# Cross-trip semaphore waits at the starts of the four stage loops, on the tensor and scalar engines

A Trainium2 kernel in raw Bass, reviewed for correctness before it was run.

## The reference

~~~python
import numpy as np
import jax
import jax.numpy as jnp
def _softmax(x, axis=-1):
    return jax.nn.softmax(x, axis=axis)
def _gelu(x):
    return jax.nn.gelu(x, approximate=True)
def _silu(x):
    return jax.nn.silu(x)
def _sigmoid(x):
    return jax.nn.sigmoid(x)
def _layernorm(x, axis=-1, eps=1e-05):
    m = jnp.mean(x, axis=axis, keepdims=True)
    v = jnp.var(x, axis=axis, keepdims=True)
    return (x - m) / jnp.sqrt(v + eps)
def _scatter_add(tgt, idx, src, axis=0):
    return tgt.at[idx].add(src)
def _segment_sum(src, seg, n):
    return jax.ops.segment_sum(src, seg, n)
kernel_name = 'mk_adaln_d2_jaxref_r8_fe2360'
def setup_inputs(seed: int=0):
    np.random.seed(seed)
    _w = jnp.asarray
    def _L0_attn_setup():
        import jax, jax.numpy as jnp
        import numpy as np
        DIM = 128
        NUM_HEADS = 16
        HEAD_DIM = DIM // NUM_HEADS
        key = jax.random.key(seed)
        k1, k2, k3, k4 = jax.random.split(key, 4)
        x = jax.random.normal(k1, (4, 512, DIM), dtype=jnp.float32)
        w_qkv = jax.random.normal(k2, (3 * DIM, DIM), dtype=jnp.float32) * (1.0 / np.sqrt(DIM))
        w_proj = jax.random.normal(k3, (DIM, DIM), dtype=jnp.float32) * (1.0 / np.sqrt(DIM))
        b_proj = jax.random.normal(k4, (DIM,), dtype=jnp.float32) * 0.01
        return {'x': x, 'w_qkv': w_qkv, 'w_proj': w_proj, 'b_proj': b_proj}
    _L0_attn_in = _L0_attn_setup()
    def _L0_ffn_setup():
        import jax, jax.numpy as jnp
        import numpy as np
        B, N, D, E, MULT = (4, 256, 128, 8, 4)
        F = D * MULT
        def _top2_gate(xn, Wg):
            logits = jnp.einsum('bnd,ed->bne', xn, Wg)
            probs = jax.nn.softmax(logits, axis=-1)
            top1 = jnp.argmax(probs, axis=-1)
            t1v = jnp.take_along_axis(probs, top1[..., None], axis=-1)[..., 0]
            masked = jnp.where(jax.nn.one_hot(top1, probs.shape[-1], dtype=bool), -jnp.inf, probs)
            top2 = jnp.argmax(masked, axis=-1)
            t2v = jnp.take_along_axis(masked, top2[..., None], axis=-1)[..., 0]
            denom = t1v + t2v + 1e-09
            combine = jnp.stack([t1v / denom, t2v / denom], axis=-1)
            idx = jnp.stack([top1, top2], axis=-1)
            return (combine, idx)
        key = jax.random.key(seed)
        ks = jax.random.split(key, 8)
        s_in = 1.0 / np.sqrt(D)
        s_hid = 1.0 / np.sqrt(F)
        return {'x': jax.random.normal(ks[0], (B, N, D), dtype=jnp.float32), 'gamma': jnp.ones((D,), dtype=jnp.float32), 'beta': jnp.zeros((D,), dtype=jnp.float32), 'Wg': jax.random.normal(ks[1], (E, D), dtype=jnp.float32) * s_in, 'W1': jax.random.normal(ks[2], (E, D, F), dtype=jnp.float32) * s_in, 'b1': jax.random.normal(ks[3], (E, F), dtype=jnp.float32) * 0.01, 'W2': jax.random.normal(ks[4], (E, F, D), dtype=jnp.float32) * s_hid, 'b2': jax.random.normal(ks[5], (E, D), dtype=jnp.float32) * 0.01}
    _L0_ffn_in = _L0_ffn_setup()
    _L0_c = _w((lambda *s: np.random.randn(*s).astype(np.float32) * 0.05)(8, 128))
    _L0_wmod = _w((lambda *s: np.random.randn(*s).astype(np.float32) * 0.05)(128, 6 * 128) * 128 ** (-0.5))
    def _L1_attn_setup():
        import jax, jax.numpy as jnp
        import numpy as np
        H = 8
        LN_EPS = 1e-05
        key = jax.random.key(seed)
        ks = jax.random.split(key, 4)
        B, S, D = (4, 256, 128)
        x = jax.random.normal(ks[0], (B, S, D), dtype=jnp.float32)
        sc = 1.0 / np.sqrt(D)
        Wq = jax.random.normal(ks[1], (D, D), dtype=jnp.float32) * sc
        Wk = jax.random.normal(ks[2], (D, D), dtype=jnp.float32) * sc
        Wv = jax.random.normal(ks[3], (D, D * H), dtype=jnp.float32) * sc
        return {'x': x, 'Wq': Wq, 'bq': jnp.zeros((D,), jnp.float32), 'Wk': Wk, 'bk': jnp.zeros((D,), jnp.float32), 'Wv': Wv, 'bv': jnp.zeros((D * H,), jnp.float32), 'gamma': jnp.ones((D,), jnp.float32), 'beta': jnp.zeros((D,), jnp.float32)}
    _L1_attn_in = _L1_attn_setup()
    def _L1_ffn_setup():
        import jax, jax.numpy as jnp
        import numpy as np
        B, S, H, E = (2, 1024, 128, 8)
        SCALE = 0.5
        key = jax.random.key(seed)
        k1, k2 = jax.random.split(key)
        x = jax.random.normal(k1, (B, S, H), dtype=jnp.float32)
        gate_w = jax.random.normal(k2, (E, H), dtype=jnp.float32) * 0.02
        coeff = SCALE * (1.0 + 0.05 * jnp.arange(E, dtype=jnp.float32))
        expert_w = coeff[:, None, None] * jnp.eye(H, dtype=jnp.float32)
        return {'x': x, 'gate_w': gate_w, 'expert_w': expert_w}
    _L1_ffn_in = _L1_ffn_setup()
    _L1_c = _w((lambda *s: np.random.randn(*s).astype(np.float32) * 0.05)(8, 128))
    _L1_wmod = _w((lambda *s: np.random.randn(*s).astype(np.float32) * 0.05)(128, 6 * 128) * 128 ** (-0.5))
    _d = {'L0_attn_x': _L0_attn_in['x'], 'L0_attn_w_qkv': _L0_attn_in['w_qkv'], 'L0_attn_w_proj': _L0_attn_in['w_proj'], 'L0_attn_b_proj': _L0_attn_in['b_proj'], 'L0_ffn_gamma': _L0_ffn_in['gamma'], 'L0_ffn_beta': _L0_ffn_in['beta'], 'L0_ffn_Wg': _L0_ffn_in['Wg'], 'L0_ffn_W1': _L0_ffn_in['W1'], 'L0_ffn_b1': _L0_ffn_in['b1'], 'L0_ffn_W2': _L0_ffn_in['W2'], 'L0_ffn_b2': _L0_ffn_in['b2'], 'L0_c': _L0_c, 'L0_wmod': _L0_wmod, 'L1_attn_Wq': _L1_attn_in['Wq'], 'L1_attn_bq': _L1_attn_in['bq'], 'L1_attn_Wk': _L1_attn_in['Wk'], 'L1_attn_bk': _L1_attn_in['bk'], 'L1_attn_Wv': _L1_attn_in['Wv'], 'L1_attn_bv': _L1_attn_in['bv'], 'L1_attn_gamma': _L1_attn_in['gamma'], 'L1_attn_beta': _L1_attn_in['beta'], 'L1_ffn_gate_w': _L1_ffn_in['gate_w'], 'L1_ffn_expert_w': _L1_ffn_in['expert_w'], 'L1_c': _L1_c, 'L1_wmod': _L1_wmod}
    _x0 = _d['L0_attn_x']
    _d['L0_attn_x'] = jax.random.normal(jax.random.fold_in(jax.random.key(seed), 1), (8, 512, 128), dtype=_x0.dtype)
    del _x0
    return _d
def reference(L0_attn_x, L0_attn_w_qkv, L0_attn_w_proj, L0_attn_b_proj, L0_ffn_gamma, L0_ffn_beta, L0_ffn_Wg, L0_ffn_W1, L0_ffn_b1, L0_ffn_W2, L0_ffn_b2, L0_c, L0_wmod, L1_attn_Wq, L1_attn_bq, L1_attn_Wk, L1_attn_bk, L1_attn_Wv, L1_attn_bv, L1_attn_gamma, L1_attn_beta, L1_ffn_gate_w, L1_ffn_expert_w, L1_c, L1_wmod):
    def _L0_attn_ref(x, w_qkv, w_proj, b_proj):
        import jax, jax.numpy as jnp
        import numpy as np
        DIM = 128
        NUM_HEADS = 16
        HEAD_DIM = DIM // NUM_HEADS
        B, N, C = x.shape
        H, D = (NUM_HEADS, C // NUM_HEADS)
        qkv = (x @ w_qkv.T).reshape(B, N, 3, H, D).transpose(2, 0, 3, 1, 4)
        q, k, v = (qkv[0], qkv[1], qkv[2])
        q = jax.nn.elu(q) + 1.0
        k = jax.nn.elu(k) + 1.0
        kv = jnp.einsum('bhnd,bhne->bhde', k, v)
        num = jnp.einsum('bhnd,bhde->bhne', q, kv)
        z = 1.0 / (jnp.einsum('bhnd,bhd->bhn', q, k.sum(axis=2)) + 1e-06)
        out = num * z[..., None]
        out = out.transpose(0, 2, 1, 3).reshape(B, N, C)
        return out @ w_proj.T + b_proj
    def _L0_ffn_ref(x, gamma, beta, Wg, W1, b1, W2, b2):
        import jax, jax.numpy as jnp
        import numpy as np
        B, N, D, E, MULT = (4, 256, 128, 8, 4)
        F = D * MULT
        def _top2_gate(xn, Wg):
            logits = jnp.einsum('bnd,ed->bne', xn, Wg)
            probs = jax.nn.softmax(logits, axis=-1)
            top1 = jnp.argmax(probs, axis=-1)
            t1v = jnp.take_along_axis(probs, top1[..., None], axis=-1)[..., 0]
            masked = jnp.where(jax.nn.one_hot(top1, probs.shape[-1], dtype=bool), -jnp.inf, probs)
            top2 = jnp.argmax(masked, axis=-1)
            t2v = jnp.take_along_axis(masked, top2[..., None], axis=-1)[..., 0]
            denom = t1v + t2v + 1e-09
            combine = jnp.stack([t1v / denom, t2v / denom], axis=-1)
            idx = jnp.stack([top1, top2], axis=-1)
            return (combine, idx)
        residual = x
        mu = jnp.mean(x, axis=-1, keepdims=True)
        var = jnp.mean(jnp.square(x - mu), axis=-1, keepdims=True)
        xn = (x - mu) / jnp.sqrt(var + 1e-05) * gamma + beta
        combine, idx = _top2_gate(xn, Wg)
        n_expert = Wg.shape[0]
        onehot = jax.nn.one_hot(idx, n_expert, dtype=x.dtype)
        gates = jnp.einsum('bns,bnse->ebn', combine, onehot)
        def body(acc, params):
            w1, b1e, w2, b2e, g = params
            h = jax.nn.gelu(jnp.einsum('bnd,df->bnf', xn, w1) + b1e, approximate=True)
            y = jnp.einsum('bnf,fd->bnd', h, w2) + b2e
            return (acc + g[..., None] * y, None)
        out, _ = jax.lax.scan(body, jnp.zeros_like(x), (W1, b1, W2, b2, gates))
        return residual + out
    def _L1_attn_ref(x, Wq, bq, Wk, bk, Wv, bv, gamma, beta):
        import jax, jax.numpy as jnp
        import numpy as np
        H = 8
        LN_EPS = 1e-05
        B, S, D = x.shape
        dk = D // H
        mu = jnp.mean(x, axis=-1, keepdims=True)
        var = jnp.mean(jnp.square(x - mu), axis=-1, keepdims=True)
        xn = (x - mu) * jax.lax.rsqrt(var + LN_EPS) * gamma + beta
        q = (xn @ Wq + bq).reshape(B, S, H, dk).transpose(0, 2, 1, 3)
        k = (xn @ Wk + bk).reshape(B, S, H, dk).transpose(0, 2, 1, 3)
        v = (xn @ Wv + bv).reshape(B, S, H, D).transpose(0, 2, 1, 3)
        scores = jnp.einsum('bhsd,bhtd->bhst', q, k) / jnp.sqrt(jnp.asarray(dk, x.dtype))
        p = jax.nn.softmax(scores, axis=-1)
        att = jnp.einsum('bhst,bhtd->bhsd', p, v)
        out = att.reshape(S, B, D, H).sum(axis=-1).reshape(B, S, D)
        return out
    def _L1_ffn_ref(x, gate_w, expert_w):
        import jax, jax.numpy as jnp
        import numpy as np
        B, S, H, E = (2, 1024, 128, 8)
        SCALE = 0.5
        scores = jnp.einsum('bsh,eh->bse', x, gate_w)
        chosen = jnp.argmax(scores, axis=-1)
        onehot = jax.nn.one_hot(chosen, gate_w.shape[0], dtype=x.dtype)
        expert_out = jnp.einsum('bsh,efh->bsef', x, expert_w)
        return x + jnp.einsum('bsef,bse->bsf', expert_out, onehot)
    x = L0_attn_x
    mod = (_silu(L0_c) @ L0_wmod).reshape(L0_c.shape[0], 6, 1, -1)
    sa, ca, ga, sb, cb, gb = (mod[:, 0], mod[:, 1], mod[:, 2], mod[:, 3], mod[:, 4], mod[:, 5])
    ga = (2 * (ga >= 0) - 1) * jnp.maximum(jnp.abs(ga), 0.25)
    gb = (2 * (gb >= 0) - 1) * jnp.maximum(jnp.abs(gb), 0.25)
    h = _layernorm(x, axis=-1) * (1 + ca) + sa
    x = x + ga * _L0_attn_ref(h, L0_attn_w_qkv, L0_attn_w_proj, L0_attn_b_proj)
    h = _layernorm(x, axis=-1) * (1 + cb) + sb
    x = x + gb * _L0_ffn_ref(h, L0_ffn_gamma, L0_ffn_beta, L0_ffn_Wg, L0_ffn_W1, L0_ffn_b1, L0_ffn_W2, L0_ffn_b2)
    mod = (_silu(L1_c) @ L1_wmod).reshape(L1_c.shape[0], 6, 1, -1)
    sa, ca, ga, sb, cb, gb = (mod[:, 0], mod[:, 1], mod[:, 2], mod[:, 3], mod[:, 4], mod[:, 5])
    ga = (2 * (ga >= 0) - 1) * jnp.maximum(jnp.abs(ga), 0.25)
    gb = (2 * (gb >= 0) - 1) * jnp.maximum(jnp.abs(gb), 0.25)
    h = _layernorm(x, axis=-1) * (1 + ca) + sa
    x = x + ga * _L1_attn_ref(h, L1_attn_Wq, L1_attn_bq, L1_attn_Wk, L1_attn_bk, L1_attn_Wv, L1_attn_bv, L1_attn_gamma, L1_attn_beta)
    h = _layernorm(x, axis=-1) * (1 + cb) + sb
    x = x + gb * _L1_ffn_ref(h, L1_ffn_gate_w, L1_ffn_expert_w)
    return x
_drawn_inputs = setup_inputs
def setup_inputs(seed=0):
    import zlib
    import numpy as np
    out = dict(_drawn_inputs(seed))
    spreads = {'L0_ffn_gamma': (1.0, 0.2),
     'L0_ffn_beta': (0.0, 0.1),
     'L1_attn_bq': (0.0, 0.767),
     'L1_attn_bk': (0.0, 2.0),
     'L1_attn_bv': (0.0, 0.1),
     'L1_attn_gamma': (1.0, 0.2),
     'L1_attn_beta': (0.0, 0.1)}
    factors = {'L0_attn_w_qkv': 3.203,
     'L0_attn_w_proj': 3.242,
     'L0_attn_b_proj': 8.0,
     'L0_ffn_b1': 44.099,
     'L0_ffn_b2': 29.5,
     'L1_ffn_gate_w': 19.97}
    for name, (base, spread) in spreads.items():
        noise = np.random.default_rng([zlib.crc32(name.encode()), seed]).standard_normal(out[name].shape)
        drawn = base * np.exp(spread * noise) if base else spread * noise
        out[name] = jnp.asarray(drawn.astype(out[name].dtype))
    for name, factor in factors.items():
        out[name] = (out[name] * factor).astype(out[name].dtype)
    return out
~~~

## The kernel before

This version passed the check below.

Parts that the change does not touch are left out, as marked.

~~~python
import concourse.bass as bass
from concourse import mybir
from contextlib import ExitStack
f32 = mybir.dt.float32
bf16 = mybir.dt.bfloat16
ALU = mybir.AluOpType
ACT = mybir.ActivationFunctionType
AX = mybir.AxisListType
P = 128
B, S, D = 8, 512, 128
PAIRS = B // 2
NT = 2 * S // P
QL = S // NT
NC = S // P
EPS = 1e-5
E = 8
F = 512
FC = F // P
H0, DH0 = 16, 8
H1, DH1 = 8, 16
KX = DH0 * H0 + H0
NTERM = 6
KS = NTERM * DH1
KM = KS + 3
STEPS = {"A": 11, "B": 29, "C": 48, "D": 56, "PA": 7, "PB": 14, "PC": 14, "PD": 7}
class Own:
# ... lines 27 to 37 left out
    def wait(self):
        if self.i is None:
            self.eng.wait_ge(self.sem, self.base + self.n)
        else:
            self.eng.wait_ge(self.sem, self.i * self.per + (self.base + self.n))
    def link(self, ins):
        self.count(ins)
        self.wait()
def build(nc, io, out):
    ctx = ExitStack()
    with ctx:
        ctx.enter_context(nc.allow_non_contiguous_dma(reason="small weights, laid out by columns once"))
        def sb(name, shape, dt=f32):
            return ctx.enter_context(nc.sbuf_tensor(name, shape, dt))
        def sem(name):
            return ctx.enter_context(nc.semaphore(name))
        X = sb("X", [P, PAIRS * NT, D])
# ... lines 55 to 94 left out
        PS = ctx.enter_context(nc.psum_tensor("PS", [P, 8, 512], f32))
# ... lines 96 to 113 left out
        s_silu, s_mod, s_modc, s_wT, s_wTc, s_wx = (sem(n) for n in (
            "silu_exp", "mod_in_psum", "mod_copied", "weights_transposed", "weights_copied", "weights_in_place"))
        a_h, a_tr, a_hT, a_q, a_kv, a_act, a_phi, a_kvx, a_kvb, a_num, a_o, a_oT, a_oTs, a_pr = (
            sem("a_" + n) for n in ("h", "tr", "hT", "q", "kv", "act", "phi", "kvx", "kvb", "num", "o", "oT", "oTs",
                                    "proj"))
        b_z, b_tr, b_xT, b_lg, b_l, b_e, b_g, b_gT, b_gTs, b_b2, b_mm, b_ge, b_y, b_ac = (
            sem("b_" + n) for n in ("z", "tr", "xT", "logits", "shifted", "exp", "gates", "gT", "gTs",
                                    "b2", "hidden", "gelu", "y", "acc"))
        c_z, c_tr, c_xT, c_qkv, c_sp, c_tk, c_tks, c_tq, c_tqs, c_s1, c_mx, c_mxs, c_tm, c_tms = (
            sem("c_" + n) for n in ("z", "tr", "xT", "qkv", "split", "kT", "kTs", "qT", "qTs", "scores", "max",
                                    "maxsplit", "qmT", "qmTs"))
        c_s2, c_p, c_pv, c_ot, c_fT, c_y, c_x = (
            sem("c_" + n) for n in ("scoresT", "probs", "pv", "out", "outT", "y", "x"))
        d_h, d_tr, d_hT, d_lg, d_mm, d_sel, d_x, d_out = (
            sem("d_" + n) for n in ("h", "tr", "hT", "logits", "expert", "selected", "x", "out"))
        def stats_and_normalise(v, own, src, dst, turn, done=None):
# ... lines 130 to 136 left out
            if done is None:
                own.link(last)
            else:
                last.then_inc(done, 1)
        def moments(p, own, turn):
# ... lines 142 to 151 left out
        NORMS = {"A": 1, "B": 2, "C": 2, "D": 1}
        NB = {"A": 0}
# ... lines 154 to 190 left out
        a2b = a2.bitcast(bf16)
        qst = a2b[:, 0:NC * H1 * 100].rearrange("p (c h k) -> p c h k", c=NC, h=H1)
        kst = a2b[:, 3200:6400].rearrange("p (c h k) -> p c h k", c=NC, h=H1)
        w1f = W1[:, :, :].rearrange("p e f -> p (e f)")
        w2f = W2[:, :, :, :].rearrange("p e c d -> p (e c d)")
        kT = w2f[:, 2048:4096].bitcast(bf16).rearrange("p (h n) -> p h n", h=H1)
        qT = sb("qT", [P, 2, S], bf16)
        qmT = sb("qmT", [P, 2, S], bf16)
        qkv = w1f[:, 0:2048].rearrange("p (b c t d) -> p b c t d", b=2, c=NC, t=2)
        vv = w1f[:, 2048:4096].rearrange("p (b c h k) -> p b c h k", b=2, c=NC, h=H1)
        OT = w2f[:, 0:2048].rearrange("p (g r b q) -> p g r b q", g=2, r=8, b=2)
        mxs = sb("mxs", [P, NC, H1])
        rs1 = sb("rs1", [P, NC * H1 * DH1])
        mr1 = sb("mr1", [P, NC * H1])
        rd1 = sb("rd1", [P, 8, 4])
        def psb(b):
            return bank(b).bitcast(bf16)
        def stage_c_scalar(a):
            with a.Fori(0, PAIRS) as i:
                for j in range(2):
                    a.wait_ge(c_tr, i * 2 + (j + 1))
                    nc.scalar.activation(
                        xT[:, :].rearrange("p (b t q) -> p b t q", b=2, t=NT)[:, :, 4 * j:4 * j + 4, :],
                        bank(j).rearrange("p (t b q) -> p b t q", t=4, b=2), ACT.Identity,
                        bias=bet1[:, :], scale=gam1[:, :]).then_inc(c_xT, 1)
                for bb in range(2):
                    for h in range(H1):
                        n = bb * H1 + h
                        a.wait_ge(c_tk, i * 16 + (n + 1))
                        nc.scalar.copy(kT[0:KM, h, :], psb(0)[0:KM, 0:512]).then_inc(c_tks, 1)
                        a.wait_ge(c_tq, i * 16 + (n + 1))
                        nc.scalar.copy(qT[0:KS, h % 2, :], psb(1)[0:KS, 0:512]).then_inc(c_tqs, 1)
                    for g in range(2):
                        m = bb * 2 + g
                        for hh in range(4):
                            n = bb * H1 + 4 * g + hh
                            a.wait_ge(c_tm, i * 16 + (n + 1))
                            nc.scalar.copy(qmT[0:KM, hh % 2, :], psb(hh % 2)[0:KM, 0:512]).then_inc(c_tms, 1)
                            if hh == 0:
                                a.wait_ge(c_pv, i * 4 + max(m - 1, 0))
                            for c2 in range(2):
                                a.wait_ge(c_s2, i * 32 + (2 * n + c2 + 1))
                                nc.scalar.activation(
                                    probs[:, g, hh, 2 * c2:2 * c2 + 2, :].rearrange("p c n -> p (c n)"),
                                    bank(2 + 2 * c2, 2), ACT.Exp, scale=DH1 ** -0.5).then_inc(c_p, 1)
                        a.wait_ge(c_pv, i * 4 + (m + 1))
                        nc.scalar.copy(OT[:, g, :, bb, :], bank(6).rearrange("p (q r) -> p r q", r=8)).then_inc(c_ot, 1)
        def stack(v, own, dst, src, first, second, third, done=None):
            s4 = src.rearrange("p c (h k) -> p c h k", h=H1)
            r = rs1[:, :].rearrange("p (c h k) -> p c h k", c=NC, h=H1)
            def blk(n):
                return dst[:, :, :, DH1 * n:DH1 * n + DH1]
            s0, n0, t0 = first
            for j in range(n0):
                own.count(nc.vector.tensor_copy(blk(s0 + j * t0), s4))
            own.wait()
            own.link(nc.vector.tensor_tensor(r, s4, blk(s0), ALU.subtract))
            s1, n1, t1 = second
            for j in range(n1):
                own.count(nc.vector.tensor_copy(blk(s1 + j * t1), r))
            own.wait()
            last = nc.vector.tensor_tensor(blk(third), r, blk(s1), ALU.subtract)
            if done is None:
                own.link(last)
            else:
                last.then_inc(done, 1)
        @block.sync
        def _(eng):
            eng.dma_start(cT[:, 0, :], io["L0_c"].rearrange("b d -> d b")).then_inc(ld["c"], 16)
            eng.dma_start(cT[:, 1, :], io["L1_c"].rearrange("b d -> d b")).then_inc(ld["c"], 16)
            eng.dma_start(wmod[:, 0, :], io["L0_wmod"]).then_inc(ld["mod"], 16)
            eng.dma_start(wmod[:, 1, :], io["L1_wmod"]).then_inc(ld["mod"], 16)
            for b in range(B):
                eng.dma_start(X[QL * (b % 2):QL * (b % 2 + 1), NT * (b // 2):NT * (b // 2 + 1), :],
                              io["L0_attn_x"][b].rearrange("(h q) d -> q h d", q=QL)).then_inc(ld["x"], 16)
            for k, t in (("L1_attn_bq", 0), ("L1_attn_bk", 1)):
                eng.dma_start(bqkv1[:, t, :], io[k].unsqueeze(0).broadcast_to([P, D])).then_inc(ld["v"], 16)
            eng.dma_start(a1[:, 8 * D:16 * D], io["L1_attn_bv"].unsqueeze(0).broadcast_to([P, 8 * D]))\
# ... lines 269 to 282 left out
        def _(p):
# ... lines 284 to 301 left out
            for c0, cols in ((0, [[-DH0, H0], [0, DH0]]), (D, [[-DH0, H0]])):
                part = blockmask[:, c0:c0 + (D if c0 == 0 else H0)]
                own.wait()
                own.count(nc.gpsimd.affine_select(out=part, in_=part, compare_op=ALU.is_ge, fill=0.0, base=0,
# ... lines 306 to 320 left out
        def _(a):
# ... lines 322 to 326 left out
            a.dma_start(gateT[:, :], io["L1_ffn_gate_w"].rearrange("e d -> d e")).then_inc(ld["wg"], 16)
            for t, k in ((gam0, "L0_ffn_gamma"), (bet0, "L0_ffn_beta"), (gam1, "L1_attn_gamma"), (bet1, "L1_attn_beta")):
                a.dma_start(t[:, :], io[k].unsqueeze(1)).then_inc(ld["wg"], 16)
            a.dma_start(wqkv1[:, 0, :], io["L1_attn_Wq"]).then_inc(ld["w1"], 16)
            a.dma_start(wqkv1[:, 1, :], io["L1_attn_Wk"]).then_inc(ld["w1"], 16)
            a.wait_ge(ld["c"], 32)
            nc.scalar.activation(cs[:, :, :], cT[:, :, :], ACT.Exp, scale=-1.0).then_inc(s_silu, 1)
            for n in range(2 * PAIRS):
                a.wait_ge(s_mod, n + 1)
                nc.scalar.copy(modb[:, n // PAIRS, n % PAIRS, :, :].rearrange("p j d -> p (j d)"),
                               PSf[:, 1024 * (n % 2):1024 * (n % 2) + 6 * D]).then_inc(s_modc, 1)
            a.wait_ge(s_wT, 1)
            nc.scalar.copy(wqkvT[:, :, :].rearrange("p t d -> p (t d)"), bank(4)[:, 0:3 * D]).then_inc(s_wTc, 1)
            nc.scalar.copy(wprojT[:, :], bank(4)[:, 3 * D:4 * D]).then_inc(s_wTc, 1)
            nc.scalar.copy(expT[:, :, :].rearrange("p e d -> p (e d)"), bank(5, 2)).then_inc(s_wTc, 1)
            with a.Fori(0, PAIRS) as i:
                for j in range(2):
                    a.wait_ge(a_tr, i * 2 + (j + 1))
                    nc.scalar.copy(xT[:, :].rearrange("p (b t q) -> p b t q", b=2, t=NT)[:, :, 4 * j:4 * j + 4, :],
                                   bank(j).rearrange("p (t b q) -> p b t q", t=4, b=2)).then_inc(a_hT, 1)
                for bb in range(2):
                    a.wait_ge(a_q, i * 2 + (bb + 1))
                    sl = slice(S * bb, S * bb + S)
                    nc.scalar.activation(hq_e[:, sl], bank(2 + bb), ACT.Exp)
                    nc.scalar.activation(hq_r[:, sl], bank(2 + bb), ACT.Relu).then_inc(a_act, 1)
                for bb in range(2):
                    a.wait_ge(a_kv, i * 2 + (bb + 1))
                    kv = bank(4 + 2 * bb, 2).rearrange("p (c n) -> p c n", c=NC)
                    nc.scalar.activation(k_e[:, bb], kv[:, :, 0:D], ACT.Exp)
                    nc.scalar.activation(k_r[:, bb], kv[:, :, 0:D], ACT.Relu)
                    nc.scalar.copy(vx[:, bb, :, 0:D], kv[:, :, D:2 * D]).then_inc(a_act, 1)
                for bb in range(2):
                    a.wait_ge(a_oT, i * 2 + (bb + 1))
                    nc.scalar.copy(oaT.rearrange("p (t b q) -> p b t q", b=2, t=NT)[:, bb],
                                   bank(bb).rearrange("p (t q) -> p t q", t=NT)).then_inc(a_oTs, 1)
            with a.Fori(0, PAIRS) as i:
                for j in range(2):
                    a.wait_ge(b_tr, i * 2 + (j + 1))
                    if j == 0:
                        a.wait_ge(b_mm, i * 64)
                    nc.scalar.activation(xT[:, 512 * j:512 * j + 512], bank(j), ACT.Identity,
                                         bias=bet0[:, :], scale=gam0[:, :]).then_inc(b_xT, 1)
                a.wait_ge(b_l, i + 1)
                nc.scalar.activation(gw["p"], gw["l"], ACT.Exp).then_inc(b_e, 1)
                for n in range(2 * E):
                    for fc in range(FC):
                        a.wait_ge(b_mm, i * 64 + (4 * n + fc + 1))
                        if fc == 0 and n >= 2:
                            a.wait_ge(b_y, i * 16 + (n - 1))
                        elif fc == 0:
                            a.wait_ge(b_y, i * 16)
                        nc.scalar.activation(hid[:, n % 2, fc, :], bank(4 + fc), ACT.Gelu_apprx_tanh,
                                             bias=b1c[:, n % E, fc:fc + 1]).then_inc(b_ge, 1)
            stage_c_scalar(a)
            with a.Fori(0, PAIRS) as i:
                for j in range(2):
                    a.wait_ge(d_tr, i * 2 + (j + 1))
                    nc.scalar.copy(xT[:, 512 * j:512 * j + 512], bank(j)).then_inc(d_hT, 1)
        @block.vector
        def _(v):
            own = Own(v, own_v)
            v.wait_ge(s_silu, 1)
            own.link(nc.vector.tensor_scalar(cs[:, :, :], cs[:, :, :], 1.0, None, ALU.add))
            own.link(nc.vector.reciprocal(cs[:, :, :], cs[:, :, :]))
            own.link(nc.vector.tensor_tensor(cs[:, :, :], cs[:, :, :], cT[:, :, :], ALU.mult))
            v.wait_ge(consts, 1)
            nc.vector.tensor_copy(cwide[:, :, :, :].rearrange("p l b q -> p (l b) q"),
                                  cs[:, :, :].rearrange("p l b -> p (l b)").unsqueeze(2).broadcast_to([P, 2 * B, QL]))\
                .then_inc(s_wx, 1)
            v.wait_ge(ld["v"], 64)
            own.count(nc.vector.tensor_reduce(wqkv1[:, 2, :], wv_raw, axis=AX.X, op=ALU.add))
            own.link(nc.vector.tensor_reduce(bqkv1[:, 2, :], bv_raw, axis=AX.X, op=ALU.add))
            v.wait_ge(s_modc, 2 * PAIRS)
            for j in (1, 4):
                mj = modb[:, :, :, j, :].rearrange("p l r d -> p (l r) d")
                own.count(nc.vector.tensor_scalar(mj, mj, 1.0, None, ALU.add))
            sgn = Zb[:, :, :]
            mag = Hb[:, :, :]
            for j in (2, 5):
                mj = modb[:, :, :, j, :].rearrange("p l r d -> p (l r) d")
                own.link(nc.vector.tensor_scalar(sgn, mj, 0.0, 2.0, ALU.is_ge, ALU.mult))
                own.link(nc.vector.tensor_scalar(mag, mj, -1.0, None, ALU.mult))
                own.link(nc.vector.tensor_tensor(mag, mag, mj, ALU.max))
                own.link(nc.vector.tensor_scalar(mag, mag, 0.25, None, ALU.max))
                own.link(nc.vector.scalar_tensor_tensor(out=mj, in0=sgn, scalar=-1.0, in1=mag, op0=ALU.add, op1=ALU.mult))
            v.wait_ge(ld["bc"], 16)
            own.link(nc.vector.tensor_tensor(gbias[:, :, :], modb[:, 0, :, 2, :],
                                             bproj[:, :].unsqueeze(1).broadcast_to([P, PAIRS, D]), ALU.mult))
            own.link(nc.vector.memset(vx[:, :, :, D:132], 1.0))
            v.wait_ge(ld["x"], 16 * B)
            with v.Fori(0, PAIRS) as i:
# ... lines 418 to 437 left out
                for bb in range(2):
# ... lines 439 to 442 left out
                    for c in range(NC):
                        last = nc.vector.tensor_tensor(
                            oa[:, bb, c].rearrange("p (h e) -> p h e", h=H0),
                            num[:, c, 0:D].rearrange("p (h e) -> p h e", h=H0),
                            rden[:, bb, c].unsqueeze(2).broadcast_to([P, H0, DH0]), ALU.mult)
                    last.then_inc(a_o, 1)
                v.wait_ge(a_pr, i + 1)
                own.link(nc.vector.tensor_tensor(Zb[:, :, :], bank(2, 2).rearrange("p (t d) -> p t d", t=NT),
# ... lines 451 to 453 left out
            with v.Fori(0, PAIRS) as i:
# ... lines 455 to 464 left out
                lg = bank(2)[:, 0:NT * E].rearrange("p (t e) -> p t e", t=NT)
                own.link(nc.vector.tensor_reduce(g["m"], lg, axis=AX.X, op=ALU.max))
                nc.vector.tensor_tensor(g["l"], lg, over_experts(g["m"]), ALU.subtract).then_inc(b_l, 1)
                v.wait_ge(b_e, i + 1)
# ... lines 469 to 471 left out
                def first_of_largest(p, t, oh):
                    own.link(nc.vector.tensor_reduce(g[t], g[p], axis=AX.X, op=ALU.max))
                    own.link(nc.vector.tensor_tensor(g["w"], g[p], over_experts(g[t]), ALU.is_ge))
                    own.link(nc.vector.tensor_tensor(g["w"], g["w"], prio_b, ALU.mult))
                    own.link(nc.vector.tensor_reduce(g["m1"], g["w"], axis=AX.X, op=ALU.max))
                    own.link(nc.vector.tensor_tensor(g[oh], g["w"], over_experts(g["m1"]), ALU.is_equal))
                first_of_largest("p", "t1", "oh1")
# ... lines 479 to 493 left out
                for n in range(2 * E):
                    v.wait_ge(b_y, i * 16 + (n + 1))
                    for t in range(4):
                        tt = 4 * (n // E) + t
                        last = nc.vector.scalar_tensor_tensor(
                            out=acc[:, tt, :], in0=bank(2 + n % 2)[:, D * t:D * t + D],
                            scalar=g["g"][:, tt, n % E:n % E + 1], in1=acc[:, tt, :], op0=ALU.mult, op1=ALU.add)
                    last.then_inc(b_ac, 1)
                    v.wait_ge(b_ac, i * 16 + (n + 1))
                own.link(nc.vector.tensor_tensor(acc, acc, modrow(0, i, 5), ALU.mult))
                own.link(nc.vector.tensor_tensor(xt, xt, acc, ALU.add))
# ... lines 505 to 509 left out
            with v.Fori(0, PAIRS) as i:
# ... lines 511 to 516 left out
                for bb in range(2):
# ... lines 518 to 528 left out
                    for h in range(H1):
                        for c in range(NC):
                            n = (bb * H1 + h) * NC + c
                            v.wait_ge(c_s1, i * 64 + (n + 1))
                            nc.vector.tensor_reduce(mxs[:, c, h:h + 1], bank(2 + n % 4), axis=AX.X, op=ALU.max)\
                                .then_inc(c_mx, 1)
                    v.wait_ge(c_mx, i * 64 + 32 * (bb + 1))
                    mq = qst[:, :, :, KS:KM]
                    mr = mr1[:, :].rearrange("p (c h) -> p c h", c=NC)
# ... lines 538 to 542 left out
                for g in range(2):
                    v.wait_ge(c_fT, i * 2 + (g + 1))
                    t = bank(2 + 2 * g, 2).rearrange("p (r h k) -> p r h k", r=8, h=4)
                    own.link(nc.vector.reciprocal(rd1[:, :, :], t[:, :, :, DH1]))
                    for hh in range(4):
                        last = nc.vector.tensor_tensor(
                            Zb[:, 4 * g + hh, :].rearrange("p (r k) -> p r k", r=8), t[:, :, hh, 0:DH1],
                            rd1[:, :, hh].unsqueeze(2).broadcast_to([P, 8, DH1]), ALU.mult)
                    own.link(last)
                own.link(nc.vector.tensor_tensor(Zb[:, :, :], Zb[:, :, :], modrow(1, i, 2), ALU.mult))
# ... lines 553 to 555 left out
            with v.Fori(0, PAIRS) as i:
# ... lines 557 to 564 left out
                lg = bank(2)[:, 0:NT * E].rearrange("p (t e) -> p t e", t=NT)
                own.link(nc.vector.tensor_reduce(g["m"], lg, axis=AX.X, op=ALU.max))
                own.link(nc.vector.tensor_tensor(g["w"], lg, over_experts(g["m"]), ALU.is_ge))
                own.link(nc.vector.tensor_tensor(g["w"], g["w"], prio_b, ALU.mult))
                own.link(nc.vector.tensor_reduce(g["m1"], g["w"], axis=AX.X, op=ALU.max))
                own.link(nc.vector.tensor_tensor(g["oh1"], g["w"], over_experts(g["m1"]), ALU.is_equal))
                for t in range(NT):
                    for e2 in range(2):
                        n = 2 * t + e2
                        v.wait_ge(d_mm, i * 16 + (n + 1))
                        for e in range(4 * e2, 4 * e2 + 4):
                            pick = nc.vector.scalar_tensor_tensor(
                                out=Hb[:, t, :], in0=bank(4 + n % 4)[:, D * (e % 4):D * (e % 4) + D],
                                scalar=g["oh1"][:, t, e:e + 1], in1=Hb[:, t, :], op0=ALU.mult, op1=ALU.add)
                            if e % 4 < 3:
                                own.link(pick)
                        pick.then_inc(d_sel, 1)
                        v.wait_ge(d_sel, i * 16 + (n + 1))
                own.link(nc.vector.tensor_tensor(Hb[:, :, :], Hb[:, :, :], modrow(1, i, 5), ALU.mult))
                nc.vector.tensor_tensor(xt, xt, Hb[:, :, :], ALU.add).then_inc(d_x, 1)
            own.end(PAIRS)
        @block.tensor
        def _(pe):
            pe.wait_ge(consts, 1)
            pe.wait_ge(ld["w0"], 48)
            for t in range(3):
                nc.tensor.transpose(bank(4)[:, D * t:D * t + D], wqkv_raw[:, t, :], identf[:, :])
            nc.tensor.transpose(bank(4)[:, 3 * D:4 * D], wproj_raw[:, :], identf[:, :])
            for e in range(E):
                last = nc.tensor.transpose(bank(5, 2)[:, D * e:D * e + D], exp_raw[:, e, :], identf[:, :])
            last.then_inc(s_wT, 1)
            pe.wait_ge(s_wx, 1)
            pe.wait_ge(ld["mod"], 32)
            for n in range(2 * PAIRS):
                if n >= 2:
                    pe.wait_ge(s_modc, n - 1)
                l, r = n // PAIRS, n % PAIRS
                lhs = cwide[:, l, 2 * r:2 * r + 2, :].rearrange("p b q -> p (b q)")
                b = 2 * (n % 2)
                nc.tensor.matmul(bank(b), lhs, wmod[:, l, 0:512], start=True, stop=True)
                nc.tensor.matmul(bank(b + 1)[:, 0:256], lhs, wmod[:, l, 512:768], start=True, stop=True)\
                    .then_inc(s_mod, 1)
            pe.wait_ge(s_wTc, 3)
            pe.wait_ge(s_modc, 2 * PAIRS)
            def transpose_tiles(src, done):
                for t in range(NT):
                    last = nc.tensor.transpose(bank(t // 4)[:, P * (t % 4):P * (t % 4) + P], src[:, t, :], identf[:, :])
                    if t % 4 == 3:
                        last.then_inc(done, 1)
            with pe.Fori(0, PAIRS) as i:
                pe.wait_ge(a_h, i + 1)
                pe.wait_ge(a_oTs, i * 2)
                transpose_tiles(Hb, a_tr)
                pe.wait_ge(a_hT, i * 2 + 2)
                pe.wait_ge(a_o, i * 2)
                for bb in range(2):
                    nc.tensor.matmul(bank(2 + bb), wqkvT[:, 0, :], xTb[:, bb, :], start=True, stop=True)\
                        .then_inc(a_q, 1)
                for bb in range(2):
                    for c in range(NC):
                        last = nc.tensor.matmul(bank(4 + 2 * bb, 2)[:, 256 * c:256 * c + 256],
                                                xTb[:, bb, P * c:P * c + P],
                                                wqkvT[:, 1:3, :].rearrange("p t d -> p (t d)"), start=True, stop=True)
                    last.then_inc(a_kv, 1)
                for bb in range(2):
                    pe.wait_ge(a_phi, i * 2 + (bb + 1))
                    for c in range(NC):
                        last = nc.tensor.matmul(bank(bb)[:, 0:D + 1], phik[:, bb, c, :], vx[:, bb, c, 0:D + 1],
                                                start=(c == 0), stop=(c == NC - 1))
                    last.then_inc(a_kvx, 1)
                for bb in range(2):
                    pe.wait_ge(a_kvb, i * 2 + (bb + 1))
                    for c in range(NC):
                        last = nc.tensor.matmul(bank(4 + 2 * bb, 2)[:, 256 * c:256 * c + KX],
                                                phiq[:, S * bb + P * c:S * bb + P * c + P], kvb[:, bb, :],
                                                start=True, stop=True)
                    last.then_inc(a_num, 1)
                for bb in range(2):
                    pe.wait_ge(a_o, i * 2 + (bb + 1))
                    for c in range(NC):
                        last = nc.tensor.transpose(bank(bb)[:, P * c:P * c + P], oa[:, bb, c, :], identf[:, :])
                    last.then_inc(a_oT, 1)
                pe.wait_ge(a_oTs, i * 2 + 2)
                for t in range(NT):
                    last = nc.tensor.matmul(bank(2 + t // 4)[:, D * (t % 4):D * (t % 4) + D], oaT[:, P * t:P * t + P], wprojT[:, :],
                                            start=True, stop=True)
                last.then_inc(a_pr, 1)
            pe.wait_ge(ld["wg"], 96)
            pe.wait_ge(ld["moe"], 64)
            with pe.Fori(0, PAIRS) as i:
                pe.wait_ge(b_z, i + 1)
                transpose_tiles(Zb, b_tr)
                pe.wait_ge(b_xT, i * 2 + 2)
                for t in range(NT):
                    last = nc.tensor.matmul(bank(2)[:, E * t:E * t + E], xT[:, P * t:P * t + P], wgT[:, :],
                                            start=True, stop=True)
                last.then_inc(b_lg, 1)
                pe.wait_ge(b_g, i + 1)
                for t in range(NT):
                    last = nc.tensor.transpose(bank(2, 2)[0:E, P * t:P * t + P], gw["g"][:, t, :], identf[:, :])
                last.then_inc(b_gT, 1)
                pe.wait_ge(b_gTs, i + 1)
                for t in range(NT):
                    last = nc.tensor.matmul(bank(0, 2)[:, D * t:D * t + D], gTs[:, P * t:P * t + P], b2r[:, :],
                                            start=True, stop=True)
                last.then_inc(b_b2, 1)
                def hidden(n):
                    for fc in range(FC):
                        pe.wait_ge(b_ge, i * 64 + (4 * (n - 1) + fc + 1) if n else i * 64)
                        nc.tensor.matmul(bank(4 + fc), W1[:, n % E, P * fc:P * fc + P],
                                         xT[:, 512 * (n // E):512 * (n // E) + 512], start=True, stop=True)\
                            .then_inc(b_mm, 1)
                def second(n):
                    pe.wait_ge(b_ge, i * 64 + 4 * (n + 1))
                    pe.wait_ge(b_ac, i * 16 + max(n - 1, 0))
                    for t in range(4):
                        for fc in range(FC):
                            last = nc.tensor.matmul(bank(2 + n % 2)[:, D * t:D * t + D],
                                                    hid[:, n % 2, fc, P * t:P * t + P], W2[:, n % E, fc, :],
                                                    start=(fc == 0), stop=(fc == FC - 1))
                    last.then_inc(b_y, 1)
                for n in range(2 * E):
                    hidden(n)
                    if n:
                        second(n - 1)
                second(2 * E - 1)
            pe.wait_ge(ld["w1"], 32)
            with pe.Fori(0, PAIRS) as i:
                pe.wait_ge(c_z, i + 1)
                transpose_tiles(Zb, c_tr)
                pe.wait_ge(c_xT, i * 2 + 2)
                for bb in range(2):
                    for c in range(NC):
                        if bb == 1 and c == 0:
                            pe.wait_ge(c_p, i * 32 + 16)
                        nc.tensor.matmul(bank(2 + c)[:, 0:3 * D], xTb[:, bb, P * c:P * c + P],
                                         wqkv1[:, :, :].rearrange("p t d -> p (t d)"), start=True, stop=True)\
                            .then_inc(c_qkv, 1)
                    pe.wait_ge(c_sp, i * 2 + (bb + 1))
                    for h in range(H1):
                        n = bb * H1 + h
                        for c in range(NC):
                            last = nc.tensor.transpose(psb(0)[0:KM, P * c:P * c + P], kst[:, c, h, 0:KM], identb[:, :])
                        last.then_inc(c_tk, 1)
                        for c in range(NC):
                            last = nc.tensor.transpose(psb(1)[0:KS, P * c:P * c + P], qst[:, c, h, 0:KS], identb[:, :])
                        last.then_inc(c_tq, 1)
                        pe.wait_ge(c_tks, i * 16 + (n + 1))
                        pe.wait_ge(c_tqs, i * 16 + (n + 1))
                        for c in range(NC):
                            k = n * NC + c
                            pe.wait_ge(c_mx, i * 64 + max(k - 3, 0))
                            nc.tensor.matmul(bank(2 + k % 4), qT[0:KS, h % 2, P * c:P * c + P], kT[0:KS, h, :],
                                             start=True, stop=True).then_inc(c_s1, 1)
                    pe.wait_ge(c_mxs, i * 2 + (bb + 1))
                    for g in range(2):
                        m = bb * 2 + g
                        for hh in range(4):
                            h = 4 * g + hh
                            n = bb * H1 + h
                            if hh >= 2:
                                pe.wait_ge(c_tms, i * 16 + (n - 1))
                            for c in range(NC):
                                last = nc.tensor.transpose(psb(hh % 2)[0:KM, P * c:P * c + P], qst[:, c, h, 0:KM],
                                                           identb[:, :])
                            last.then_inc(c_tm, 1)
                            pe.wait_ge(c_tms, i * 16 + (n + 1))
                            for c in range(NC):
                                if c % 2 == 0:
                                    pe.wait_ge(c_p, i * 32 + max(2 * n + c // 2 - 1, 0))
                                last = nc.tensor.matmul(bank(2 + c), kT[0:KM, h, P * c:P * c + P],
                                                        qmT[0:KM, hh % 2, :], start=True, stop=True)
                                if c % 2:
                                    last.then_inc(c_s2, 1)
                        pe.wait_ge(c_p, i * 32 + 8 * (m + 1))
                        pe.wait_ge(c_ot, i * 4 + m)
                        for c in range(NC):
                            for hh in range(4):
                                last = nc.tensor.matmul(bank(6)[32 * hh:32 * hh + 32, :], vv[:, bb, c, 4 * g + hh, :],
                                                        probs[:, g, hh, c, :], start=(c == 0), stop=(c == NC - 1))
                        last.then_inc(c_pv, 1)
                pe.wait_ge(c_ot, i * 4 + 4)
                for g in range(2):
                    for r in range(8):
                        src = OT[:, g, r].rearrange("p b q -> p (b q)")
                        last = nc.tensor.transpose(bank(2 + 2 * g, 2)[:, P * r:P * r + P], src, identf[:, :])
                    last.then_inc(c_fT, 1)
                pe.wait_ge(c_x, i + 1)
            with pe.Fori(0, PAIRS) as i:
                pe.wait_ge(d_h, i + 1)
                transpose_tiles(Hb, d_tr)
                pe.wait_ge(d_hT, i * 2 + 2)
                for t in range(NT):
                    last = nc.tensor.matmul(bank(2)[:, E * t:E * t + E], xT[:, P * t:P * t + P], gateT[:, :],
                                            start=True, stop=True)
                last.then_inc(d_lg, 1)
                for t in range(NT):
                    for e2 in range(2):
                        n = 2 * t + e2
                        pe.wait_ge(d_sel, i * 16 + max(n - 3, 0))
                        nc.tensor.matmul(bank(4 + n % 4), xT[:, P * t:P * t + P],
                                         expT[:, 4 * e2:4 * e2 + 4, :].rearrange("p e d -> p (e d)"),
                                         start=True, stop=True).then_inc(d_mm, 1)
_INS = ['L0_attn_x', 'L0_attn_w_qkv', 'L0_attn_w_proj', 'L0_attn_b_proj', 'L0_ffn_gamma', 'L0_ffn_beta', 'L0_ffn_Wg',
        'L0_ffn_W1', 'L0_ffn_b1', 'L0_ffn_W2', 'L0_ffn_b2', 'L0_c', 'L0_wmod', 'L1_attn_Wq', 'L1_attn_bq', 'L1_attn_Wk',
        'L1_attn_bk', 'L1_attn_Wv', 'L1_attn_bv', 'L1_attn_gamma', 'L1_attn_beta', 'L1_ffn_gate_w', 'L1_ffn_expert_w',
        'L1_c', 'L1_wmod']
def kernel(**inputs):
    import numpy as _np
    import concourse.bacc as _bacc
    from concourse import mybir as _mybir
    from concourse.bass_utils import run_bass_kernel_spmd as _run
    nc = _bacc.Bacc("TRN2", target_bir_lowering=False, num_devices=1)
    arrays, io = {}, {}
    for name in _INS:
        a = _np.ascontiguousarray(inputs[name])
        arrays[f"in_{name}_dram"] = a
        io[name] = nc.dram_tensor(f"in_{name}_dram", a.shape, _mybir.dt.from_np(a.dtype), kind="ExternalInput").ap()
    out = nc.dram_tensor("out_0_dram", (B, S, D), _mybir.dt.float32, kind="ExternalOutput").ap()
    build(nc, io, out)
    r = _run(nc, [arrays], core_ids=[0])
    return r.results[0]["out_0_dram"]
~~~

## The change

The change thins out the waits that the tensor and scalar engines issue in stages A to D. Waits whose target was only the total of earlier trips (`i * 2`, `i * 4`, `i * 16`, `i * 32`, `i * 64`) are dropped, because another wait or the order of the pipeline already implies them. Within a trip every wait keeps its target, so buffers and banks are handed over as before with fewer sequencer instructions.

~~~diff
--- before.py
+++ after.py
@@ -225,10 +225,10 @@
                         for hh in range(4):
                             n = bb * H1 + 4 * g + hh
                             a.wait_ge(c_tm, i * 16 + (n + 1))
                             nc.scalar.copy(qmT[0:KM, hh % 2, :], psb(hh % 2)[0:KM, 0:512]).then_inc(c_tms, 1)
-                            if hh == 0:
-                                a.wait_ge(c_pv, i * 4 + max(m - 1, 0))
+                            if hh == 0 and m >= 2:
+                                a.wait_ge(c_pv, i * 4 + (m - 1))
                             for c2 in range(2):
                                 a.wait_ge(c_s2, i * 32 + (2 * n + c2 + 1))
                                 nc.scalar.activation(
                                     probs[:, g, hh, 2 * c2:2 * c2 + 2, :].rearrange("p c n -> p (c n)"),
@@ -361,10 +361,8 @@
                                    bank(bb).rearrange("p (t q) -> p t q", t=NT)).then_inc(a_oTs, 1)
             with a.Fori(0, PAIRS) as i:
                 for j in range(2):
                     a.wait_ge(b_tr, i * 2 + (j + 1))
-                    if j == 0:
-                        a.wait_ge(b_mm, i * 64)
                     nc.scalar.activation(xT[:, 512 * j:512 * j + 512], bank(j), ACT.Identity,
                                          bias=bet0[:, :], scale=gam0[:, :]).then_inc(b_xT, 1)
                 a.wait_ge(b_l, i + 1)
                 nc.scalar.activation(gw["p"], gw["l"], ACT.Exp).then_inc(b_e, 1)
@@ -372,10 +370,8 @@
                     for fc in range(FC):
                         a.wait_ge(b_mm, i * 64 + (4 * n + fc + 1))
                         if fc == 0 and n >= 2:
                             a.wait_ge(b_y, i * 16 + (n - 1))
-                        elif fc == 0:
-                            a.wait_ge(b_y, i * 16)
                         nc.scalar.activation(hid[:, n % 2, fc, :], bank(4 + fc), ACT.Gelu_apprx_tanh,
                                              bias=b1c[:, n % E, fc:fc + 1]).then_inc(b_ge, 1)
             stage_c_scalar(a)
             with a.Fori(0, PAIRS) as i:
@@ -612,12 +608,10 @@
                     if t % 4 == 3:
                         last.then_inc(done, 1)
             with pe.Fori(0, PAIRS) as i:
                 pe.wait_ge(a_h, i + 1)
-                pe.wait_ge(a_oTs, i * 2)
                 transpose_tiles(Hb, a_tr)
                 pe.wait_ge(a_hT, i * 2 + 2)
-                pe.wait_ge(a_o, i * 2)
                 for bb in range(2):
                     nc.tensor.matmul(bank(2 + bb), wqkvT[:, 0, :], xTb[:, bb, :], start=True, stop=True)\
                         .then_inc(a_q, 1)
                 for bb in range(2):
@@ -669,15 +663,17 @@
                                             start=True, stop=True)
                 last.then_inc(b_b2, 1)
                 def hidden(n):
                     for fc in range(FC):
-                        pe.wait_ge(b_ge, i * 64 + (4 * (n - 1) + fc + 1) if n else i * 64)
+                        if n:
+                            pe.wait_ge(b_ge, i * 64 + (4 * (n - 1) + fc + 1))
                         nc.tensor.matmul(bank(4 + fc), W1[:, n % E, P * fc:P * fc + P],
                                          xT[:, 512 * (n // E):512 * (n // E) + 512], start=True, stop=True)\
                             .then_inc(b_mm, 1)
                 def second(n):
                     pe.wait_ge(b_ge, i * 64 + 4 * (n + 1))
-                    pe.wait_ge(b_ac, i * 16 + max(n - 1, 0))
+                    if n >= 2:
+                        pe.wait_ge(b_ac, i * 16 + (n - 1))
                     for t in range(4):
                         for fc in range(FC):
                             last = nc.tensor.matmul(bank(2 + n % 2)[:, D * t:D * t + D],
                                                     hid[:, n % 2, fc, P * t:P * t + P], W2[:, n % E, fc, :],
@@ -712,9 +708,10 @@
                         pe.wait_ge(c_tks, i * 16 + (n + 1))
                         pe.wait_ge(c_tqs, i * 16 + (n + 1))
                         for c in range(NC):
                             k = n * NC + c
-                            pe.wait_ge(c_mx, i * 64 + max(k - 3, 0))
+                            if k >= 4:
+                                pe.wait_ge(c_mx, i * 64 + (k - 3))
                             nc.tensor.matmul(bank(2 + k % 4), qT[0:KS, h % 2, P * c:P * c + P], kT[0:KS, h, :],
                                              start=True, stop=True).then_inc(c_s1, 1)
                     pe.wait_ge(c_mxs, i * 2 + (bb + 1))
                     for g in range(2):
@@ -729,16 +726,17 @@
                                                            identb[:, :])
                             last.then_inc(c_tm, 1)
                             pe.wait_ge(c_tms, i * 16 + (n + 1))
                             for c in range(NC):
-                                if c % 2 == 0:
-                                    pe.wait_ge(c_p, i * 32 + max(2 * n + c // 2 - 1, 0))
+                                if c % 2 == 0 and 2 * n + c // 2 >= 2:
+                                    pe.wait_ge(c_p, i * 32 + (2 * n + c // 2 - 1))
                                 last = nc.tensor.matmul(bank(2 + c), kT[0:KM, h, P * c:P * c + P],
                                                         qmT[0:KM, hh % 2, :], start=True, stop=True)
                                 if c % 2:
                                     last.then_inc(c_s2, 1)
                         pe.wait_ge(c_p, i * 32 + 8 * (m + 1))
-                        pe.wait_ge(c_ot, i * 4 + m)
+                        if m:
+                            pe.wait_ge(c_ot, i * 4 + m)
                         for c in range(NC):
                             for hh in range(4):
                                 last = nc.tensor.matmul(bank(6)[32 * hh:32 * hh + 32, :], vv[:, bb, c, 4 * g + hh, :],
                                                         probs[:, g, hh, c, :], start=(c == 0), stop=(c == NC - 1))
@@ -760,9 +758,10 @@
                 last.then_inc(d_lg, 1)
                 for t in range(NT):
                     for e2 in range(2):
                         n = 2 * t + e2
-                        pe.wait_ge(d_sel, i * 16 + max(n - 3, 0))
+                        if n >= 4:
+                            pe.wait_ge(d_sel, i * 16 + (n - 3))
                         nc.tensor.matmul(bank(4 + n % 4), xT[:, P * t:P * t + P],
                                          expT[:, 4 * e2:4 * e2 + 4, :].rearrange("p e d -> p (e d)"),
                                          start=True, stop=True).then_inc(d_mm, 1)
 _INS = ['L0_attn_x', 'L0_attn_w_qkv', 'L0_attn_w_proj', 'L0_attn_b_proj', 'L0_ffn_gamma', 'L0_ffn_beta', 'L0_ffn_Wg',
~~~

## The check

The check is the build for the chip, then a run in the instruction-level simulator with its race detector on. The run must end, and the outputs must be finite and agree with the reference within bounds. The ways it can end:

A. it passes
B. a data race: two accesses to the same memory (SBUF, PSUM or DRAM) that nothing orders, a PSUM bank conflict among them
C. a semaphore race: a wait that different increments can meet, or an increment or clear that is not ordered with a wait and can change what the wait sees
D. deadlock or hang: instructions wait on each other for ever, whether the build finds the cycle, the simulator stops, or the run times out
E. NaN or inf turns up in an output or on the way
F. wrong values: finite, but they differ from the reference by more than the check allows
G. a read of memory that was never written or still holds another tile's data, or an access out of bounds
H. the build refuses the kernel: no space, an operand or instruction that the hardware rules do not allow, or a check of the builder such as low-precision accumulation
I. the chip stops the program with an error

## The review, before the run

Removing waits cannot create a deadlock, and no increment moved. On trip 0 every removed wait had target 0. The question is whether, on trips 1 to 3, each one is implied by something that remains.

**Covered by the same engine's own earlier wait**
- Stage A `a_oTs, i * 2` (banks 0 and 1): PE waited `a_oTs, i * 2 + 2` before the projection in the previous trip.
- Stage A `a_o, i * 2` (banks 4 to 7): PE waited `a_o, i * 2 + (bb + 1)` for both halves before the `oa` transposes.
- Stage B `b_mm, i * 64` before ACT overwrites `xT`: ACT's last gelu (n=15, fc=3) waited for 4*15+3+1 = 64.
- Stage B `b_ge, i * 64` before `hidden(0)`: `second(15)` waited for 4*16 = 64.
- Stage C `c_pv, i * 4` before `probs`, m=0 and 1: ACT waits `c_pv, i * 4 + (m + 1)` before each `OT` copy, so 4 by the end of a trip.
- Stage C `c_mx` for k=0..3: PE waited `c_mxs, i * 2 + 2`, which Vector raises only after `c_mx` reaches the trip's 64. This trip's `c_sp` also orders banks 2 to 5.
- Stage C `c_p` for n=0: PE waited 8*(3+1) = 32 before the last PV product. This trip's max reads of banks 2 to 5 precede `c_mxs, i * 2 + 1`.
- Stage C `c_ot` for m=0: PE waited `c_ot, i * 4 + 4` before the output transposes.

**Covered only through another engine**
- `b_y, i * 16` before ACT writes `hid`. In the previous trip ACT directly saw only 14, so `second(14)` and `second(15)` may still be reading. ACT now waits `b_tr, i * 2 + 1`. PE raises it after `second(15)` in its own order, and the Trainium skill's TensorE page says matmuls complete in program order. `b_mm` before the gelu follows too.
- `b_ac, i * 16` before `second(0)` and `second(1)`. PE directly saw 14, leaving Vector's n=14 and n=15 reads of banks 2 and 3. Vector ends each n with `v.wait_ge(b_ac, ...)` before going on. PE then waits `b_z`, `b_g` and `b_gTs` at `i + 1`; the `gTs` copy reads these same PSUM banks, which Pool cannot do and ACT's listed code does not. The logits matmul into bank 2 already depended on this chain in the passing version.
- `d_sel, i * 16` before the expert matmuls n=0..3. PE directly saw only 12, so picks 12 to 15 on banks 4 to 7 remain. PE waits `d_h, i + 1`, raised when the new `Hb` is ready. Each pick accumulates into `Hb`, so `Hb` cannot be rewritten before the last pick; Vector also waits `d_sel` after every group.

**Boundaries of the new conditions**
- `k >= 4`, `n >= 4`, `n >= 2`, `m >= 2` and `2 * n + c // 2 >= 2` each drop exactly the cases where the old `max(..., 0)` gave 0. n=1, c=0 in stage C still waits for `c_p` 1, and k=4 still waits for `c_mx` 1.
- `if m` and `if n` drop only the zero cases.

**Other checks**
- Semaphores touched keep their single incrementing engine, and nothing is cleared, so no wait gains a second way to be met.
- Shapes, dtypes, start flags and arithmetic are unchanged; no first write moved.

The least trusted place is the stage D `d_sel` removal, since the lines that raise `d_h` are not shown. The in-place use of `Hb` closes it: the passing version could not be free of races on `Hb` otherwise.

Chances: A 93%, B 4%, C 1%, D 0.5%, E 0.3%, F 0.6%, G 0.2%, H 0.2%, I 0.2%.

Forecast: A

## The result

The version passed the check.

## Which parts matter

Each of these was run through the same check:

- the change without its part at lines 616 to 673 (from `pe.wait_ge(a_oTs, i * 2)`) of the kernel before: passed the check
- the change without its part at lines 716 to 734 (from `pe.wait_ge(c_mx, i * 64 + max(k - 3, 0))`) of the kernel before: passed the check
- the change without its part at lines 740 to 764 (from `pe.wait_ge(c_ot, i * 4 + m)`) of the kernel before: passed the check

## Why

The version passes because each removed wait had target 0 on the first trip and repeated, on later trips, an order that other lines already give. No increment was touched. The kept targets are the old ones, and the new `if` conditions drop exactly the cases where the old target was only the total of earlier trips.

**Same engine, already waited.** Several totals had been reached by the same engine near the end of the previous trip.
- PE passed `pe.wait_ge(a_oTs, i * 2 + 2)` and both `a_o, i * 2 + (bb + 1)`.
- PE also passed `pe.wait_ge(b_ge, i * 64 + 4 * (n + 1))` with n = 15, which is 64.
- In stage C, PE passed `c_p` at 8 * 4 = 32 and `c_ot, i * 4 + 4`.
- ACT passed `b_mm` at 4 * 15 + 3 + 1 = 64, and `c_pv, i * 4 + (m + 1)` with m = 3, which is 4.

**`hid` in stage B.** ACT itself had seen `b_y` only up to 14, while `second(14)` and `second(15)` read both halves of `hid`. Vector, however, waits `v.wait_ge(b_y, i * 16 + (n + 1))` up to 16 before it ends the trip. In the next trip it raises `b_l`, and ACT waits `a.wait_ge(b_l, i + 1)` before the first gelu. That chain runs over semaphores and Vector's program order.

**Banks 2 and 3 in stage B.** PE had seen `b_ac` only up to 14, so Vector's reads for n = 14 (bank 2) and n = 15 (bank 3) were not directly covered. Before `second(0)`, PE already writes bank 2 with the logits and `bank(2, 2)` with the gate transposes. In the kernel before, neither write stood behind a `b_ac` wait in its own trip, and that kernel passed with the race detector on. So the order was carried by `b_z`, `b_g` and the Vector chain before them.

**Banks 4 to 7 in stage D.** PE had seen `d_sel` only up to 12. Vector waits `v.wait_ge(d_sel, i * 16 + (n + 1))` up to 16 and then still uses `Hb`. PE starts the next trip with `pe.wait_ge(d_h, i + 1)`, and the new `Hb` must come after the last pick. The lines that raise `d_h` are left out above. The earlier pass supports this order, because the old `d_sel` wait came after `d_h` and could not have protected the rewrite of `Hb`.

**Banks 2 to 5 in stage C.** For k = 0 to 3, `pe.wait_ge(c_sp, i * 2 + (bb + 1))` orders the `qkv` reads first. In the previous trip PE itself had passed `c_mx` only up to 60 of 64, but Vector waits for all 64 in `v.wait_ge(c_mx, i * 64 + 32 * (bb + 1))`, and PE then passed `c_mxs, i * 2 + 2` and `pe.wait_ge(c_x, i + 1)`; the lines that raise these two are left out above.

**Small slips that would break it (not run).**
- With `k >= 5`, k = 4 would write bank 2 with no wait for Vector's maximum of k = 0.
- With `n >= 3` in `second`, n = 2 would overwrite bank 2 while Vector may still read n = 0.
- With `n >= 5` in stage D, n = 4 would overwrite bank 4 in the same way.

By contrast, the kept `c_pv` wait at m >= 2 is weaker than the one ACT passed at the end of m - 1, so a slip there should do no harm (not run).

**What the runs show.** Restoring the waits at lines 616 to 673, at 716 to 734 or at 740 to 764 also passes. It is the full pass that shows that the waits are not needed in the simulated run; these runs add that putting a part back does no harm. None of them shows which remaining line carries each order. No run restores the ACT waits alone or the `b_ac` wait alone, and no run shows whether time was saved.

## On a chip

No chip run is shown, so it stays open whether the shorter chains hold under the chip's own timing. The Trainium skill's PSUM page says that two engines on one bank and quadrant at once raise `PSUM_COLLISION` and can return wrong data, so the inferred orders for banks 2 to 7 are what a chip run would test.

## The review in hindsight

The forecast was right. The deciding step was to split the removed waits into those covered by a wait the same engine had already passed and those where it had seen only 14 or 12. `c_mx`, of which PE itself had passed only 60 of 64, went into the first group because PE had passed `c_mxs`, which also runs through Vector. The three in the second group, `b_y`, `b_ac` and `d_sel`, were then traced through other engines.

The strongest single argument was "The logits matmul into bank 2 already depended on this chain in the passing version". It uses the earlier pass to close a gap that left-out lines would otherwise leave. The `Hb` argument for `d_sel` works the same way.

One closure held but could have rested on less. For `b_y` the review used the TensorE page's rule that matmuls complete in program order. The shown lines also give a semaphore chain: Vector's `b_y` wait up to 16, then `b_l`, then ACT's `a.wait_ge(b_l, i + 1)` ahead of the gelus. That chain needs PE's completion order only within each `second(n)`, whose last matmul raises `b_y`, and not from `second(15)` on to the next trip's transposes.

## What to carry to other kernels

When a change drops waits on the totals of earlier loop trips, find for each one the highest count that the waiting engine itself has passed. If it falls short of the total, as 14 of 16 did here, name the chain through another engine that covers the last few users.

A version that passed the race detector is evidence too: an earlier write to the same bytes with no such wait in front of it suggests that another order exists in the simulated run. Check that this order does not run through another of the dropped waits. Check the first index that still waits against the number of buffers, since that boundary is where a dropped zero case can become a dropped real one.
